# A change to a kernel

A Trainium2 kernel in raw Bass. Each change is traced through the code before it is run; then its result is given, and at the end why.

## The inputs

From the reference program:

~~~python
kernel_name = 'mk_metaformer_d4_conv_nchw256_r2_1d916c'
~~~

The reference program's inputs, by name, type and shape:

~~~text
x: float32 [8, 128, 32, 32]
L0_conv_w_off: float32 [27, 128, 3, 3]
L0_conv_b_off: float32 [27]
L0_conv_w_conv: float32 [128, 1152]
L0_ffn_gate_w: float32 [128, 8]
L0_ffn_gate_b: float32 [8]
L0_ffn_W1: float32 [8, 128, 256]
L0_ffn_b1: float32 [8, 256]
L0_ffn_W2: float32 [8, 256, 128]
L0_ffn_b2: float32 [8, 128]
L1_conv_weight: float32 [128, 128, 3, 3]
L1_conv_bias: float32 [128]
L1_ffn_W_gat: float32 [128, 16]
L1_ffn_att_src: float32 [4, 4]
L1_ffn_att_dst: float32 [4, 4]
L1_ffn_b_gat: float32 [16]
L1_ffn_ln_gamma: float32 [16]
L1_ffn_ln_beta: float32 [16]
L1_ffn_W1: float32 [4, 128, 256]
L1_ffn_b1: float32 [4, 256]
L1_ffn_W2: float32 [4, 256, 128]
L1_ffn_b2: float32 [4, 128]
L1_ffn_edge_index: int32 [2, 524288]
L2_conv_W_in: float32 [128, 512]
L2_conv_conv_w: float32 [256, 1, 4]
L2_conv_conv_b: float32 [256]
L2_conv_W_x: float32 [256, 40]
L2_conv_W_dt: float32 [8, 256]
L2_conv_b_dt: float32 [256]
L2_conv_A_log: float32 [256, 16]
L2_conv_D: float32 [256]
L2_conv_W_out: float32 [256, 128]
L2_ffn_router_w: float32 [8, 128]
L2_ffn_w1: float32 [8, 128, 128]
L2_ffn_b1: float32 [8, 128]
L2_ffn_w2: float32 [8, 128, 128]
L2_ffn_b2: float32 [8, 128]
L3_conv_W: float32 [128, 128, 3, 3]
L3_ffn_gate_w: float32 [128, 8]
L3_ffn_gate_b: float32 [8]
L3_ffn_w1: float32 [8, 128, 512]
L3_ffn_b1: float32 [8, 512]
L3_ffn_w2: float32 [8, 512, 128]
L3_ffn_b2: float32 [8, 128]
~~~

## The kernel

This version passes the check below. Parts that the changes do not touch are left out, as marked.

~~~python
from contextlib import ExitStack
import numpy as np
import concourse.bass as bass
from concourse import mybir
FP32 = mybir.dt.float32
I32 = mybir.dt.int32
U32 = mybir.dt.uint32
BF16 = mybir.dt.bfloat16
ALU = mybir.AluOpType
ACT = mybir.ActivationFunctionType
AX = mybir.AxisListType
P = 128
IMAGES, SIDE = 8, 32
POS = SIDE * SIDE
TOKENS = IMAGES * POS
BLK = 512
BLOCKS = TOKENS // BLK
TILES = TOKENS // P
PADDED = SIDE + 2
TAPS = 9
HUGE = 1.0e30
class Link:
    def __init__(self, eng, sem, base=0, apart=False):
        self.eng, self.sem, self.base, self.n, self.apart = eng, sem, base, 0, apart
    def __call__(self, ins):
        self.n += 1
        ins.then_inc(self.sem, 1)
        self.eng.wait_ge(self.sem, self.base + self.n)
        if self.apart:
            self.eng.nop(nofuse=True)
class Core:
    def __init__(self, nc, a, ctx):
        self.nc, self.a, self.ctx, self.sems = nc, a, ctx, []
        self.x = ctx.enter_context(nc.sbuf_tensor("x_act", [P, TOKENS], FP32))
        self.pad = ctx.enter_context(nc.sbuf_tensor("normed", [P, IMAGES * PADDED * PADDED], FP32))
        self.ident = ctx.enter_context(nc.sbuf_tensor("identity", [P, P], FP32))
        self.ones = ctx.enter_context(nc.sbuf_tensor("ones_row", [1, P], FP32))
        self.mean = ctx.enter_context(nc.sbuf_tensor("mean_matrix", [P, P], FP32))
        self.scores = ctx.enter_context(nc.sbuf_tensor("scores", [P, TILES, 4], FP32))
        self.pair = [ctx.enter_context(nc.psum_tensor(f"banks{i}", [P, 2 * BLK], FP32)) for i in range(4)]
        self.bank = [self.pair[i // 2][:, (i % 2) * BLK:(i % 2 + 1) * BLK] for i in range(8)]
    def sem(self, name):
        self.sems.append(self.nc.alloc_semaphore(name=name))
        return self.sems[-1]
# ... lines 45 to 48 left out
    def image(self, b):
        return self.pad[:, :].rearrange("p (b y x) -> p b y x", b=IMAGES, y=PADDED)[:, b, :, :]
# ... lines 51 to 55 left out
        def _(sp):
            for b in range(IMAGES):
                sp.dma_start(K.x[:, b * POS:(b + 1) * POS], a["x"][b].rearrange("c y x -> c (y x)")).then_inc(x_in, 16)
            sp.dma_start(K.ident[:, :], a["identity"]).then_inc(const, 16)
            sp.wait_ge(x_in, 16 * IMAGES)
            sp.wait_ge(const, 16)
        @block.vector
        def _(dve):
            dve.memset(K.mean[:, :], 1.0 / P)
            dve.memset(K.ones[:, :], 1.0)
# ... lines 66 to 70 left out
        def _(sp):
            for b in range(IMAGES):
                sp.dma_start(a["out"][b].rearrange("c y x -> c (y x)"), K.x[:, b * POS:(b + 1) * POS]).then_inc(stored, 16)
            sp.wait_ge(stored, 16 * IMAGES)
def layernorm(K, tag, eps, padded):
    nc = K.nc
    sem = lambda name: K.sem(f"{tag}_{name}")
# ... lines 78 to 87 left out
    def grid(t):
        return t.rearrange("p (y x) -> p y x", x=SIDE) if padded else t
    with ExitStack() as ctx:
        sq = [ctx.enter_context(nc.sbuf_tensor(f"{tag}_sq{h}", [P, BLK], FP32)) for h in range(TURN)]
        row = ctx.enter_context(nc.sbuf_tensor(f"{tag}_row", [1, TOKENS], FP32))
        deal = ctx.enter_context(nc.sbuf_tensor(f"{tag}_deal", [P, TILES + 1], FP32))
        mean, var, scale = K.bank[0:4], K.bank[4:8], K.bank[0:4]
        with nc.Block() as block:
            @block.sync
            def _(sp):
                sp.wait_ge(row_ready, BLOCKS)
                sp.dma_start(deal[:, 0:TILES], row[:, :].rearrange("o (p t) -> o p t", p=P)).then_inc(dealt, 16)
                sp.wait_ge(inverted, 1)
                sp.dma_start(row[:, :].rearrange("o (p t) -> o p t", p=P), deal[:, 0:TILES]).then_inc(gathered, 16)
# ... lines 102 to 129 left out
            def _(dve):
# ... lines 131 to 135 left out
                with dve.Fori(0, BLOCKS // TURN) as i:
                    for h in range(TURN):
                        dve.wait_ge(mean_ready, i * TURN + h + 1)
                        dve.tensor_tensor(view(i, h), grid(K.x[:, columns(i, h)]), grid(mean[h][:, :]), ALU.subtract).then_inc(centred, 1)
                dve.wait_ge(rooted, 1)
                dve.reciprocal(deal[:, 0:TILES], deal[:, 0:TILES]).then_inc(inverted, 1)
                with dve.Fori(0, BLOCKS // TURN) as i:
                    for h in range(TURN):
                        dve.wait_ge(spread, i * TURN + h + 1)
                        dve.tensor_tensor(view(i, h), view(i, h), grid(scale[h][:, :]), ALU.mult).then_inc(normed, 1)
# ... lines 146 to 149 left out
        last = pe.matmul(out, weights[:, t, :], rhs, start=(t == 0), stop=(t == TAPS - 1))
    return last
def conv_residual(K, tag, weight, bias=None):
    nc = K.nc
    loaded, w_ready, conv_done, added = K.sem(tag + "_w_loaded"), K.sem(tag + "_w_ready"), K.sem(tag + "_conv_done"), K.sem(tag + "_added")
    chain = K.sem(tag + "_chain")
    extreme, reduced = K.sem(tag + "_extreme"), K.sem(tag + "_reduced")
    with ExitStack() as ctx:
        w = ctx.enter_context(nc.sbuf_tensor(tag + "_w", [P, TAPS, P], FP32))
        bt = ctx.enter_context(nc.sbuf_tensor(tag + "_bias", [P, 1], FP32))
        s = ctx.enter_context(nc.sbuf_tensor(tag + "_scales", [P, 8], FP32))
        acc = K.bank[0:2]
        with nc.Block() as block:
            @block.sync
            def _(sp):
                sp.dma_start(w[:, :, :], weight).then_inc(loaded, 16)
                if bias is not None:
                    sp.dma_start(bt[:, :], bias).then_inc(loaded, 16)
            @block.gpsimd
            def _(pool):
                if bias is not None:
                    pool.wait_ge(extreme, 1)
                    pool.partition_all_reduce(s[:, 2:4], s[:, 0:2], P, bass.bass_isa.ReduceOp.max).then_inc(reduced, 1)
            @block.tensor
            def _(pe):
                pe.wait_ge(w_ready, 1)
                with pe.Fori(0, IMAGES) as i:
                    for h in range(2):
                        pe.wait_ge(added, i * 2 + h + 1)
                        conv_taps(pe, K, i, h, acc[h][:, :], w).then_inc(conv_done, 1)
            @block.vector
            def _(dve):
                dve.wait_ge(loaded, 16 if bias is None else 32)
                if bias is None:
                    dve.memset(bt[:, :], 0.0).then_inc(w_ready, 1)
                    dve.wait_ge(w_ready, 1)
                else:
                    link = Link(dve, chain)
                    flat = w[:, :, :].rearrange("p t o -> p (t o)")
                    link(dve.tensor_reduce(s[:, 0:1], flat, AX.X, ALU.max))
                    link(dve.tensor_reduce(s[:, 1:2], flat, AX.X, ALU.min))
                    dve.tensor_scalar(s[:, 1:2], s[:, 1:2], -1.0, None, ALU.mult).then_inc(extreme, 1)
                    dve.wait_ge(reduced, 1)
                    magic = 12582912.0
                    link(dve.tensor_tensor(s[:, 4:5], s[:, 2:3], s[:, 3:4], ALU.add))
                    link(dve.tensor_scalar(s[:, 4:5], s[:, 4:5], 1.0 / 255.0, None, ALU.mult))
                    link(dve.reciprocal(s[:, 6:7], s[:, 4:5]))
                    link(dve.tensor_tensor(s[:, 5:6], s[:, 2:3], s[:, 6:7], ALU.mult))
                    link(dve.tensor_scalar(s[:, 5:6], s[:, 5:6], -1.0, 255.0, ALU.mult, ALU.add))
                    link(dve.tensor_scalar(s[:, 5:6], s[:, 5:6], 0.0, 255.0, ALU.max, ALU.min))
                    link(dve.tensor_scalar(s[:, 5:6], s[:, 5:6], magic, -magic, ALU.add, ALU.add))
                    link(dve.tensor_scalar(flat, flat, s[:, 6:7], s[:, 5:6], ALU.mult, ALU.add))
                    link(dve.tensor_scalar(flat, flat, 0.0, 255.0, ALU.max, ALU.min))
                    link(dve.tensor_scalar(flat, flat, magic, -magic, ALU.add, ALU.add))
                    dve.tensor_scalar(flat, flat, s[:, 5:6], s[:, 4:5], ALU.subtract, ALU.mult).then_inc(w_ready, 1)
                dve.sem_inc(added, 2)
                with dve.Fori(0, IMAGES) as i:
                    for h in range(2):
# ... lines 208 to 363 stand in the diff
    link(dve.tensor_tensor(tmp, v, wide(top), ALU.is_equal))
    link(dve.tensor_tensor(tmp, tmp, idx, ALU.mult))
    link(dve.tensor_reduce(m, tmp, AX.X, ALU.min))
    link(dve.tensor_tensor(hot, idx, wide(m), ALU.is_equal))
def moe(K, tag, E, F, kind, names):
    nc, a = K.nc, K.a
    C = F // P
    STEPS = E * C
    w1d, b1d, w2d, b2d, gwd, gbd = [a[n] if n else None for n in names]
    s = lambda n: K.sem(f"{tag}_{n}")
    loaded = s("loaded")
    R = 3 * E
    with ExitStack() as ctx:
        sb = lambda n, shape, dt=FP32: ctx.enter_context(nc.sbuf_tensor(f"{tag}_{n}", shape, dt))
        gT, g16 = sb("gT", [R, TOKENS]), sb("g16", [R, TOKENS], BF16)
        L = sb("L", [P, TILES, E])
        w1 = sb("w1", [P, E, F])
        b1, b2 = sb("b1", [P, STEPS]), sb("b2", [R, P])
        pick32, pick = sb("pick32", [R, E]), sb("pick", [R, E], BF16)
        wload, w2_in, pick_in, pick_ready = s("weights_in"), s("w2_in"), s("pick_in"), s("pick_ready")
        with ExitStack() as inner:
            sc = lambda n, shape: inner.enter_context(nc.sbuf_tensor(f"{tag}_{n}", shape, FP32))
            gw, gb = sc("gw", [P, E]), sc("gb", [P, E])
            idx, tmp, hot1, hot2, p, p2 = [sc(n, [P, TILES, E]) for n in ("idx", "tmp", "hot1", "hot2", "p", "p2")]
            m, m1, m2, den = [sc(n, [P, TILES]) for n in ("m", "m1", "m2", "den")]
            parts = sc("parts", [P, TILES, 3, E])
            coarse, middle = [inner.enter_context(nc.sbuf_tensor(f"{tag}_{n}", [P, TILES, E], BF16)) for n in ("coarse", "middle")]
            hot3 = sc("hot3", [P, TILES, 3, E]) if kind == "first" else None
            hotT = sc("hotT", [R, TOKENS]) if kind == "first" else None
            zero = sc("zero", [R, 1]) if kind == "first" else None
            logits, shifted, exped, chain = s("logits"), s("shifted"), s("exped"), s("chain")
            gated, turned, copied, idx_in = s("gated"), s("turned"), s("copied"), s("idx_in")
            wide = lambda t: t[:, :].unsqueeze(2).broadcast_to([P, TILES, E])
            turns = [(parts, gT)] + ([(hot3, hotT)] if kind == "first" else [])
            with nc.Block() as block:
                @block.sync
                def _(sp):
                    if kind != "given":
                        sp.dma_start(gw[:, :], gwd).then_inc(loaded, 16)
                    sp.dma_start(idx[:, :, :], a[f"index{E}"]).then_inc(idx_in, 16)
# ... lines 404 to 409 left out
                    sp.dma_start(pick32[:, :], a[f"pick{E}"]).then_inc(pick_in, 16)
                @block.tensor
                def _(pe):
                    if kind != "given":
                        pe.wait_ge(loaded, 16)
                        for t in range(TILES):
                            last = pe.matmul(K.bank[0][:, t * E:(t + 1) * E], K.pad[:, t * P:(t + 1) * P], gw[:, :], start=True, stop=True)
# ... lines 417 to 419 left out
                    for src, _ in turns:
                        for g in range(BLOCKS):
# ... lines 422 to 425 left out
                            last.then_inc(turned, 1)
                            n += 1
                @block.scalar
                def _(act):
                    act.wait_ge(shifted, 1)
                    act.activation(p[:, :, :], tmp[:, :, :], ACT.Exp).then_inc(exped, 1)
                    n = 0
                    for _, dst in turns:
                        for g in range(BLOCKS):
                            act.wait_ge(turned, n + 1)
                            act.copy(dst[:, g * BLK:(g + 1) * BLK], K.bank[1 + n % 2][0:R, :]).then_inc(copied, 1)
                            n += 1
# ... lines 438 to 510 left out
        gate_spread, hid_ready, act_done, hid_gated, y_ready, added, ychain = (
            s("gate_spread"), s("hidden_ready"), s("activated"), s("hidden_gated"), s("y_ready"), s("added"), s("ychain"))
        LAG = 2
        with nc.Block() as block:
            @block.sync
            def _(sp):
                sp.dma_start(w2[:, :, :], w2d.rearrange("e (c f) d -> f (e c) d", f=P)).then_inc(w2_in, 16)
            @block.tensor
            def _(pe):
# ... lines 520 to 522 left out
                with pe.Fori(0, IMAGES) as i:
                    for h in range(2):
                        n = i * 2 + h
                        cols = bass.ds(i * POS + h * BLK, BLK)
# ... lines 527 to 541 left out
            def _(act):
                if kind != "first":
                    act.preload_act_table_set("gelu_and_others")
                act.wait_ge(wload, 16 * 5)
                with act.Fori(0, IMAGES) as i:
                    for h in range(2):
                        n = i * 2 + h
                        for k in range(STEPS):
                            act.wait_ge(hid_ready, n * STEPS + k + 1)
                            act.activation(hid[k % 3][:, :], h_bank[k % 3][:, :], ACT.Relu if kind == "first" else ACT.Gelu, bias=b1[:, k:k + 1]).then_inc(act_done, 1)
            @block.vector
            def _(dve):
# ... lines 554 to 556 left out
                with dve.Fori(0, IMAGES) as i:
                    for h in range(2):
# ... lines 559 to 565 left out
                        blk = K.x[:, bass.ds(i * POS + h * BLK, BLK)]
# ... lines 567 to 584 left out
D_INNER, D_STATE, D_CONV, DT_RANK = 256, 16, 4, 8
# ... lines 586 to 588 left out
DT_ROWS = 96
ROWS = DT_ROWS + DT_RANK
# ... lines 591 to 597 left out
def state_space(K, tag):
    nc, a = K.nc, K.a
    sem = lambda name: K.sem(f"{tag}_{name}")
# ... lines 601 to 605 left out
    loaded, const_ready, diag_ready, chain = sem("loaded"), sem("const_ready"), sem("diag_ready"), sem("chain_act")
    xm_made, conv_made, rows_made, dt_made, gate_made, out_made = [
        sem(n) for n in ("xm_made", "conv_made", "rows_made", "dt_made", "gate_made", "out_made")]
    xm_ready, raw_ready, xs_ready, rows_ready, logged, dt_ready = [
        sem(n) for n in ("xm_ready", "raw_ready", "xs_ready", "rows_ready", "logged", "dt_ready")]
    coarse_ready, remnant_ready, finer_ready, split_done = [sem(n) for n in ("coarse_ready", "remnant_ready", "finer_ready", "split_done")]
    gate_ready, sg_ready, y_gated, out_added = [sem(n) for n in ("gate_ready", "sg_ready", "y_gated", "out_added")]
    rows_stored, dtx_ready, fed, decay_ready, scanned, carried = [
        sem(n) for n in ("rows_stored", "dtx_ready", "fed", "decay_ready", "scanned", "carried")]
    c_spread, weighted_dve, weighted_pool, summed_dve, summed_pool, y_out = [
        sem(n) for n in ("c_spread", "weighted_dve", "weighted_pool", "summed_dve", "summed_pool", "y_out")]
# ... lines 617 to 626 left out
    with ExitStack() as ctx:
        sb = lambda n, shape, dt=FP32: ctx.enter_context(nc.sbuf_tensor(f"{tag}_{n}", shape, dt))
# ... lines 629 to 635 left out
        rest, remnant = sb("rest", [ROWS, POS]), sb("remnant", [DT_ROWS, POS])
        pick = sb("pick", [DT_ROWS, 2 * D_STATE], BF16)
        parts = [sb(f"parts{j}", [DT_ROWS, POS], BF16) for j in range(2)]
# ... lines 639 to 645 left out
        y_bank, c_bank, bank = K.bank[4:6], K.bank[6], K.bank[7]
        both = lambda t: t[:, :].unsqueeze(1).broadcast_to([P, HALVES, BLK])
        piece = lambda c: slice(c * BLK, (c + 1) * BLK)
        grid = lambda t: t.rearrange("p (y x) -> p y x", x=SIDE)
# ... lines 650 to 1048 left out
LANE = 128
CHUNK = P * LANE
EC = EDGES // CHUNK
# ... lines 1052 to 1054 left out
ROW = HEADS * (1 + EXPERTS1)
STATE = HEADS * (2 + EXPERTS1)
NODE_BITS, EDGE_BITS, LANE_BITS = 13, 19, 7
# ... lines 1058 to 1073 left out
    low = 1 << bit
# ... lines 1075 to 1083 left out
        last = dve.tensor_tensor(b[:, :, d, :, 1, :], x, z, ALU.min if d else ALU.max)
# ... lines 1085 to 1087 left out
    sem = lambda name: K.sem(f"{tag}_{name}")
    loaded, steps, turned, moved = sem("edges_loaded"), sem("steps"), sem("turned"), sem("moved")
# ... lines 1090 to 1098 left out
            def _(sp):
                for j in range(2):
                    sp.dma_start(raw[j][:, :], a["L1_ffn_edge_index"][j].rearrange("(p f) -> p f", p=P)).then_inc(loaded, 16)
                sp.dma_start(sign[:, :], a["sort_sign"]).then_inc(loaded, 16)
                sp.wait_ge(zeros_made, 1)
                for table in tables:
                    n, width = EDGES // P // ZERO_ROWS, ZERO_ROWS * table.shape[1]
                    sp.dma_start(table.rearrange("(p n e) f -> p n (e f)", p=P, n=n), zeros[:, 0:width].unsqueeze(1).broadcast_to([P, n, width])).then_inc(cleared, 16)
                sp.wait_ge(cleared, 16 * len(tables))
            @block.gpsimd
            def _(pool):
                pool.memset(zeros, 0.0).then_inc(zeros_made, 1)
# ... lines 1111 to 1141 left out
            def _(act):
                cur, turns = 0, 0
                for what, layout, bit, direction, k in plan:
                    if what == "turn":
                        for q in (2, 3):
                            act.wait_ge(turned, 4 * turns + q + 1)
                            move(act, True, layout, k, q, keys[1 - cur]).then_inc(moved, 1)
                        turns += 1
                    cur = 1 - cur
# ... lines 1151 to 1183 left out
def graph_attention(K, tag):
    nc, a = K.nc, K.a
    sem = lambda name: K.sem(f"{tag}_{name}")
    dram = lambda n, shape: nc.dram_tensor(f"{tag}_{n}", shape, FP32, kind="Internal").ap()
# ... lines 1188 to 1190 left out
    with ExitStack() as ctx:
        sb = lambda n, shape, dt=FP32: ctx.enter_context(nc.sbuf_tensor(f"{tag}_{n}", shape, dt))
        count, first, end = sb("count", [P, TILES]), sb("first", [P, TILES]), sb("end", [P, TILES])
# ... lines 1194 to 1196 left out
        with ExitStack() as outer:
# ... lines 1198 to 1201 left out
            with ExitStack() as inner:
                keys = [inner.enter_context(nc.sbuf_tensor(f"{tag}_keys{j}", [P, COLS], FP32)) for j in range(2)]
# ... lines 1204 to 1211 left out
        sb = lambda n, shape, dt=FP32: ctx.enter_context(K.nc.sbuf_tensor(f"{tag}_{n}", shape, dt))
        self.src_idx, self.dstf, self.node_rows, self.dst_rows = src_idx, dstf, node_rows, dst_rows
        self.idx = [sb(f"idx{j}", [P, LANE + 1], I32) for j in range(2)]
        self.rows = [sb(f"rows{j}", [P, LANE, HEADS, 1 + EXPERTS1]) for j in range(2)]
        self.begin = [sb(f"begin{j}", [P, HEADS]) for j in range(2)]
        self.idx_ready = K.sem(f"{tag}_idx_ready")
        self.rows_in, self.first_in = [[K.sem(f"{tag}_{n}{j}") for j in range(2)] for n in ("rows_in", "first_in")]
# ... lines 1219 to 1222 left out
        pool.indirect_dma_start(out=self.begin[j][:, :], out_offset=None, in_=self.dst_rows,
                                in_offset=bass.IndirectOffsetOnAxis(ap=self.idx[j][:, LANE:LANE + 1], axis=0)).then_inc(self.first_in[j], 16)
# ... lines 1225 to 1231 left out
def count_edges(K, tag, keys, lo, src_idx, dstf, count, first, end, chunks, sources):
    nc, a = K.nc, K.a
    sem = lambda name: K.sem(f"{tag}_{name}")
    chain, loaded, hot_ready, hot_used, bank_free, added, summed = sem("chain"), sem("loaded"), sem("hot_ready"), sem("hot_used"), sem("bank_free"), sem("added"), sem("summed")
    all_ones, counted_real, chunks_known = sem("all_ones"), sem("counted_real"), sem("chunks_known")
    G = 16
# ... lines 1238 to 1240 left out
        sb = lambda n, shape, dt=FP32: ctx.enter_context(nc.sbuf_tensor(f"{tag}_{n}", shape, dt))
        hi = keys
        iota, below = sb("iota", [P, P]), sb("below", [P, P])
        ones, zero = sb("ones", [P, P]), sb("zero", [P, TILES])
# ... lines 1245 to 1249 left out
            def _(sp):
                sp.dma_start(iota[:, :], a["column_number"]).then_inc(loaded, 16)
                sp.dma_start(below[:, :], a["strictly_below"]).then_inc(loaded, 16)
            @block.gpsimd
            def _(pool):
                for j in range(2):
                    pool.wait_ge(sources.idx_ready, j + 1)
                    pool.nop(nofuse=True)
                    sources.gather(pool, j)
# ... lines 1259 to 1329 left out
def node_tables(K, tag, h, asrc, adst, node_rows, dst_rows):
    nc, a = K.nc, K.a
    sem = lambda name: K.sem(f"{tag}_{name}")
    loaded, made, chain, stored = sem("loaded"), sem("made"), sem("chain"), sem("stored")
    HE = HEADS * EXPERTS1
    with ExitStack() as ctx:
        sb = lambda n, shape, dt=FP32: ctx.enter_context(nc.sbuf_tensor(f"{tag}_{n}", shape, dt))
# ... lines 1337 to 1340 left out
            def _(sp):
                sp.dma_start(w[:, :], a["L1_ffn_W_gat"]).then_inc(loaded, 16)
                sp.dma_start(att[:, :, :], a["L1_ffn_att"]).then_inc(loaded, 16)
                sp.wait_ge(chain, 6)
                sp.dma_start(node_rows.rearrange("(t p) f -> p t f", p=P), h[:, :, :, :].rearrange("p t a b -> p t (a b)")).then_inc(stored, 16)
                sp.dma_start(dst_rows.rearrange("(t p) f -> p t f", p=P), adst[:, :, :]).then_inc(stored, 16)
                sp.wait_ge(stored, 16 * 2)
            @block.tensor
            def _(pe):
                pe.wait_ge(loaded, 32)
                for t in range(TILES):
                    last = pe.matmul(K.pair[0][:, t * HE:(t + 1) * HE], K.pad[:, t * P:(t + 1) * P], w[:, :], start=True, stop=True)
                last.then_inc(made, 1)
# ... lines 1354 to 1367 left out
    sem = lambda name: K.sem(f"{tag}_{name}")
    chain, placed = sem("chain"), sem("placed")
    with ExitStack() as ctx:
        t = ctx.enter_context(nc.sbuf_tensor(f"{tag}_t", [P, TILES], FP32))
        idx = ctx.enter_context(nc.sbuf_tensor(f"{tag}_idx", [P, TILES], I32))
        with nc.Block() as block:
            @block.vector
            def _(dve):
                link = Link(dve, chain)
                link(dve.tensor_scalar(t[:, :], count[:, :], 0.0, float(SCAT_SKIP), ALU.is_equal, ALU.mult))
                link(dve.tensor_tensor(idx[:, :], t[:, :], first[:, :], ALU.add))
            @block.gpsimd
            def _(pool):
                pool.wait_ge(chain, 2)
                for n in range(TILES):
                    pool.indirect_dma_start(out=dst_at_start, out_offset=bass.IndirectOffsetOnAxis(ap=idx[:, n:n + 1], axis=0),
                                            in_=adst[:, n, :], in_offset=None, bounds_check=EDGES - 1, oob_is_err=False).then_inc(placed, 16)
                pool.wait_ge(placed, 16 * TILES)
def edge_pass(K, tag, dstf, dst_at_start, edge_rows, runs, chunks, sources):
    nc = K.nc
    sem = lambda name: K.sem(f"{tag}_{name}")
    W = 1 + EXPERTS1
    rows, begin, rows_in, first_in = sources.rows, sources.begin, sources.rows_in, sources.first_in
    start_in, used, chain = [sem("start_in0"), sem("start_in1")], sem("used"), sem("chain")
    exp_in, exp_out, stored = sem("exp_in"), sem("exp_out"), [sem("stored0"), sem("stored1")]
    with ExitStack() as ctx:
        sb = lambda n, shape, dt=FP32: ctx.enter_context(nc.sbuf_tensor(f"{tag}_{n}", shape, dt))
# ... lines 1395 to 1501 left out
    sem = lambda name: K.sem(f"{tag}_{name}")
    turned, taken, chain, exp_in, exp_out, back, laid, stored = (
        sem("turned"), sem("taken"), sem("chain"), sem("exp_in"), sem("exp_out"), sem("back"), sem("laid"), sem("stored"))
# ... lines 1505 to 1507 left out
        top, sums, firsts, lasts = t
# ... lines 1509 to 1564 left out
            def _(sp):
                sp.wait_ge(laid, 2)
                sp.dma_start(run_rows.rearrange("(c p) a -> p c a", p=P), runs[:, :, 0:2, :].rearrange("p c s a -> p c (s a)")).then_inc(stored, 16)
                sp.wait_ge(stored, 16)
def node_scores(K, tag, count, first, end, h, asrc, adst, edge_rows, run_rows):
    nc, a = K.nc, K.a
    sem = lambda name: K.sem(f"{tag}_{name}")
    chain, loaded, idx_ready, ends_in, runs_in, exp_in, exp_out, root_in, root_out = [
        sem(n) for n in ("chain", "loaded", "idx_ready", "ends_in", "runs_in", "exp_in", "exp_out", "root_in", "root_out")]
    W, HE = 1 + EXPERTS1, HEADS * EXPERTS1
    with ExitStack() as ctx:
        sb = lambda n, shape, dt=FP32: ctx.enter_context(nc.sbuf_tensor(f"{tag}_{n}", shape, dt))
# ... lines 1577 to 1585 left out
            def _(sp):
                sp.dma_start(gat[:, :, :], a["L1_ffn_gat"]).then_inc(loaded, 16)
            @block.gpsimd
            def _(pool):
                pool.wait_ge(idx_ready, 2)
                for t in range(TILES):
                    pool.indirect_dma_start(out=er[:, t, :, :].rearrange("p a b -> p (a b)"), out_offset=None, in_=edge_rows,
                                            in_offset=bass.IndirectOffsetOnAxis(ap=end_idx[:, t:t + 1], axis=0)).then_inc(ends_in, 16)
                    pool.indirect_dma_start(out=cr[:, t, :, :, :].rearrange("p s a b -> p (s a b)"), out_offset=None, in_=run_rows,
                                            in_offset=bass.IndirectOffsetOnAxis(ap=run_idx[:, t:t + 1], axis=0)).then_inc(runs_in, 16)
            @block.scalar
            def _(act):
                act.wait_ge(exp_in, 1)
                act.activation(w[:, :, :, :], w[:, :, :, :], ACT.Exp).then_inc(exp_out, 1)
                act.wait_ge(root_in, 1)
                act.activation(stat2[:, :], stat2[:, :], ACT.Sqrt, bias=epsilon[:, 0:1], scale=1.0 / HE).then_inc(root_out, 1)
# ... lines 1602 to 1655 left out
        K = Core(nc, a, ctx)
# ... lines 1657 to 1681 left out
    w_off, b_off = v["L0_conv_w_off"].transpose(1, 2, 3, 0).reshape(P, TAPS, 3 * TAPS), v["L0_conv_b_off"]
# ... lines 1683 to 1685 left out
    for to, src, at in ((DY_ROWS, 0, y), (DX_ROWS, TAPS, x), (MASK_ROWS, 2 * TAPS, 0 * x)):
# ... lines 1687 to 1727 left out
~~~

## The check

Each version is built for the chip and then run in the instruction-level simulator with its race detector on. The run must end, and the outputs must be finite and agree with the reference within bounds. A version can fail by a data race, a semaphore race, a deadlock, NaN or inf, wrong values, a read of memory that it has not written, or a refusal by the build. The simulator fills memory that was never written with NaN and refuses most reads of bytes that still belong to an earlier tile.

## Change 1, to the kernel above

~~~diff
--- before.py
+++ after.py
@@ -208,156 +208,256 @@
                         dve.wait_ge(conv_done, i * 2 + h + 1)
                         blk = K.x[:, bass.ds(i * POS + h * BLK, BLK)]
                         dve.scalar_tensor_tensor(blk, acc[h][:, :], bt[:, 0:1], blk, ALU.add, ALU.add).then_inc(added, 1)
-MASK_ROWS, DY_ROWS, DX_ROWS, OFF_ROWS = 0, 32, 64, 96
+DY_ROWS, DX_ROWS, MASK_ROWS, OFF_ROWS = 0, TAPS, 2 * TAPS, 3 * TAPS
 CHUNKS = POS // P
+ANCHORS = SIDE + 1
+CORNERS = 4
 def deformable(K, tag):
     nc, a = K.nc, K.a
     sem = lambda name: K.sem(f"{tag}_{name}")
-    STEPS = 2 * TAPS
-    LAG = 2
-    ZS = 3
-    ZW = TAPS * P // ZS
-    ZN = CHUNKS * ZS
-    loaded = sem("loaded")
-    img_ready, off_made, off_ready, sig_ready = sem("img_ready"), sem("off_made"), sem("off_ready"), sem("sig_ready")
-    z_made, z_copied = sem("z_made"), [sem("z_copied_scalar"), sem("z_copied_vector")]
-    bc_ready, ax_ready, abs_done, masked = sem("bc_ready"), sem("ax_ready"), sem("abs_done"), sem("masked")
-    coarse_ready, rest_ready, middle_ready, fine_ready, grouped, pick_ready = (
-        sem("coarse_ready"), sem("rest_ready"), sem("middle_ready"), sem("fine_ready"), sem("grouped"), sem("pick_ready"))
-    b_ready, used, added, chain = sem("b_ready"), sem("used"), sem("added"), sem("chain")
+    SLOTS = 4
+    N = IMAGES * CHUNKS
+    HALF = CHUNKS // 2
+    GROUP = 2
+    IMAGE_STORES = 16 * CORNERS * (CHUNKS + 2)
+    GATHERS = 16 * TAPS
+    tables = [nc.dram_tensor(f"{tag}_table{b}", (ANCHORS * ANCHORS, CORNERS * P), FP32, kind="Internal").ap() for b in range(IMAGES)]
+    loaded, zero_made = sem("loaded"), sem("zero_made")
+    img_ready, off_conved, off_flat, off_made, off_taken, masked, idx_ready, weights = (
+        sem("img_ready"), sem("off_conved"), sem("off_flat"), sem("off_made"), sem("off_taken"), sem("masked"), sem("idx_ready"), sem("weights"))
+    tok_turned, tok_out, table_in = sem("tok_turned"), sem("tok_out"), [sem(f"table_in{j}") for j in range(2)]
+    rows_in = [sem(f"rows_in{r}") for r in range(SLOTS)]
+    scaled, low_done, summed, turned, z_out, conved, added, chain = (
+        sem("scaled"), sem("low_done"), sem("summed"), sem("turned"), sem("z_out"), sem("conved"), sem("added"), sem("chain"))
     with ExitStack() as ctx:
-        sb = lambda n, shape: ctx.enter_context(nc.sbuf_tensor(f"{tag}_{n}", shape, FP32))
+        sb = lambda n, shape, dt=FP32: ctx.enter_context(nc.sbuf_tensor(f"{tag}_{n}", shape, dt))
         w_off, w_conv = sb("w_off", [P, TAPS, OFF_ROWS]), sb("w_conv", [P, TAPS * P])
-        b_off, base = sb("b_off", [OFF_ROWS, 1]), sb("base", [OFF_ROWS, POS])
-        neg_qy, neg_qx = sb("neg_qy", [P, CHUNKS]), sb("neg_qx", [P, 1])
-        img, off, z = sb("img", [P, POS]), sb("off", [OFF_ROWS, POS]), sb("z", [P, CHUNKS, TAPS * P])
-        sb16 = lambda n, shape: ctx.enter_context(nc.sbuf_tensor(f"{tag}_{n}", shape, BF16))
-        rest, rows = sb("rest", [OFF_ROWS, POS]), sb16("rows", [3 * 32, 3, POS])
-        parts = [sb16(n, [OFF_ROWS, POS]) for n in ("coarse", "middle", "fine")]
-        pick = sb16("pick", [3 * 32, 32])
-        hats = [sb(f"hats{j}", [P, CHUNKS, BLK]) for j in range(3)]
-        hx = [sb(f"hx{j}", [P, BLK]) for j in range(2)]
-        hxm = [sb(f"hxm{j}", [P, BLK]) for j in range(2)]
-        acc, dy_bank, dx_bank, m_bank = K.bank[0:2], K.bank[2:4], K.bank[4:6], K.bank[6]
-        off_bank = [K.bank[7], K.bank[6]]
-        z_bank = K.bank[2:6]
+        neg_qy, neg_qx, b_off = sb("neg_qy", [P, CHUNKS]), sb("neg_qx", [P, 1]), sb("b_off", [P, OFF_ROWS])
+        base, zero = sb("base", [P, CHUNKS, OFF_ROWS]), sb("zero", [ANCHORS, P])
+        img, flat = sb("img", [P, POS]), sb("flat", [OFF_ROWS, POS])
+        tok = sb("tok", [P, CHUNKS, P])
+        rows = [sb(f"rows{r}", [P, TAPS, CORNERS, P]) for r in range(SLOTS)]
+        sums = [sb(f"sums{j}", [P, TAPS, P]) for j in range(2)]
+        zt = [sb(f"zt{j}", [P, TAPS, GROUP * P]) for j in range(2)]
+        off = sb("off", [P, CHUNKS, OFF_ROWS])
+        mask = sb("mask", [P, CHUNKS, TAPS])
+        clip, near, over, dist = [sb(n, [P, CHUNKS, 2 * TAPS]) for n in ("clip", "near", "over", "dist")]
+        whole = sb("whole", [P, CHUNKS, 2 * TAPS], I32)
+        hat0, hat1 = sb("hat0", [P, CHUNKS, 2 * TAPS]), sb("hat1", [P, CHUNKS, 2 * TAPS])
+        line = sb("line", [P, CHUNKS, TAPS])
+        idx = [sb(f"idx{j}", [P, CHUNKS * TAPS], I32) for j in range(2)]
+        w_top = [sb(f"w_top{j}", [P, CHUNKS, TAPS, 2]) for j in range(2)]
+        eight, ninth = K.pair[0][:, :].rearrange("p (t n) -> p t n", n=P), K.bank[2][:, 0:P]
+        out_bank, tok_bank, off_conv = K.bank[3][:, 0:GROUP * P], K.bank[4], K.bank[5][0:OFF_ROWS, :]
+        off_bank = K.bank[6][:, 0:CHUNKS * OFF_ROWS].rearrange("p (k r) -> p k r", r=OFF_ROWS)
+        w_low = [K.bank[7][:, j * 256:j * 256 + CHUNKS * TAPS * 2].rearrange("p (k t x) -> p k t x", t=TAPS, x=2) for j in range(2)]
         with nc.Block() as block:
             @block.sync
             def _(sp):
                 for to, src in ((w_off, "L0_conv_w_off"), (w_conv, "L0_conv_w_conv")):
                     sp.dma_start(to[:, :, :] if to is w_off else to[:, :], a[src]).then_inc(loaded, 16)
-                for to, src in ((b_off, "L0_conv_b_off"), (base, "position_rows"), (neg_qy, "neg_qy"), (neg_qx, "neg_qx")):
+                for to, src in ((neg_qy, "neg_qy"), (neg_qx, "neg_qx")):
                     sp.dma_start(to[:, :], a[src]).then_inc(loaded, 16)
-                with sp.Fori(0, IMAGES) as i:
-                    sp.wait_ge(fine_ready, i + 1)
-                    sp.wait_ge(used, i * STEPS + 3)
-                    for q in range(3):
-                        for m in range(3):
-                            sp.dma_start(rows[32 * m:32 * m + 32, q, :], parts[m][32 * q:32 * q + 32, :]).then_inc(grouped, 16)
+                sp.dma_start(b_off[:, :], a["L0_conv_b_off"].rearrange("r o -> o r").broadcast_to([P, OFF_ROWS])).then_inc(loaded, 16)
+                sp.wait_ge(zero_made, 1)
+                for b in range(IMAGES):
+                    grid = tables[b].rearrange("(y x) (c d) -> y x c d", x=ANCHORS, d=P)
+                    for c in range(CORNERS):
+                        dy, dx = c // 2, c % 2
+                        sp.dma_start(grid[dy * SIDE, :, c, :], zero[:, :]).then_inc(table_in[b % 2], 16)
+                        sp.dma_start(grid[1 - dy:1 - dy + SIDE, dx * SIDE, c, :], zero[0:SIDE, :]).then_inc(table_in[b % 2], 16)
+                    for q in range(HALF):
+                        sp.wait_ge(tok_out, b * HALF + q + 1)
+                        for k in (2 * q, 2 * q + 1):
+                            for c in range(CORNERS):
+                                y0, x0 = 4 * k + 1 - c // 2, 1 - c % 2
+                                sp.dma_start(grid[y0:y0 + 4, x0:x0 + SIDE, c, :], tok[:, k, :]).then_inc(table_in[b % 2], 16)
+            @block.gpsimd
+            def _(pool):
+                pool.memset(zero[:, :], 0.0).then_inc(zero_made, 1)
+                for n in range(N):
+                    b, k, r = n // CHUNKS, n % CHUNKS, n % SLOTS
+                    if k == 0:
+                        pool.wait_ge(idx_ready, b + 1)
+                        pool.wait_ge(table_in[b % 2], (b // 2 + 1) * IMAGE_STORES)
+                    if n >= SLOTS:
+                        pool.wait_ge(summed, n - SLOTS + 1)
+                    pool.nop(nofuse=True)
+                    for t in range(TAPS):
+                        pool.indirect_dma_start(out=rows[r][:, t, :, :].rearrange("p c d -> p (c d)"), out_offset=None, in_=tables[b],
+                                                in_offset=bass.IndirectOffsetOnAxis(ap=idx[b % 2][:, k * TAPS + t:k * TAPS + t + 1], axis=0)).then_inc(rows_in[r], 16)
             @block.tensor
             def _(pe):
-                pe.wait_ge(loaded, 96)
-                pe.wait_ge(pick_ready, 3)
-                pe.sem_inc(used, 3)
-                with pe.Fori(0, IMAGES) as i:
-                    pe.wait_ge(abs_done, i * STEPS + 2)
-                    pe.wait_ge(masked, i * STEPS)
-                    pe.nop()
-                    for h in range(2):
-                        for t in range(TAPS):
-                            rhs = K.image(i)[:, 16 * h + t // 3:16 * h + t // 3 + 16, t % 3:t % 3 + SIDE]
-                            last = pe.matmul(off_bank[h][0:OFF_ROWS, :], w_off[:, t, :], rhs, start=(t == 0), stop=(t == TAPS - 1))
-                        last.then_inc(off_made, 1)
-                    pe.wait_ge(img_ready, i + 1)
-                    for k in range(ZN):
-                        if k >= 4:
-                            pe.wait_ge(z_copied[k % 2], i * (ZN // 2) + k // 2 - 1)
-                        c, j = k // ZS, k % ZS
-                        pe.matmul(z_bank[k % 4][:, 0:ZW], img[:, c * P:(c + 1) * P], w_conv[:, j * ZW:(j + 1) * ZW], start=True, stop=True).then_inc(z_made, 1)
+                def offsets(b, h):
+                    if h or b:
+                        pe.wait_ge(off_flat, 2 * b + h)
+                    for t in range(TAPS):
+                        at = K.image(b)[:, 16 * h + t // 3:16 * h + t // 3 + 16, t % 3:t % 3 + SIDE]
+                        last = pe.matmul(off_conv, w_off[:, t, :], at, start=(t == 0), stop=(t == TAPS - 1))
+                    last.then_inc(off_conved, 1)
+                def turn_offsets(b, h):
+                    pe.wait_ge(off_flat, 2 * b + h + 1)
+                    if b:
+                        pe.wait_ge(off_taken, b)
+                    for k in range(HALF):
+                        at = (h * HALF + k) * P
+                        last = pe.transpose(off_bank[:, h * HALF + k, :], flat[:, at:at + P], K.ident[0:OFF_ROWS, 0:OFF_ROWS])
+                    last.then_inc(off_made, 1)
+                def front(b, q):
+                    if q in (1, 2):
+                        turn_offsets(b, q - 1)
+                    if q in (0, 1):
+                        offsets(b, q)
+                    if q == 0:
+                        pe.wait_ge(img_ready, b + 1)
+                    if b * HALF + q:
+                        pe.wait_ge(tok_out, b * HALF + q)
                     for j in range(2):
-                        pe.wait_ge(z_copied[j], (i + 1) * (ZN // 2))
-                    pe.wait_ge(grouped, (i + 1) * (16 * 9))
-                    for s in range(STEPS + LAG):
-                        if s < STEPS:
-                            h, t = s // TAPS, s % TAPS
-                            cols = slice(h * BLK, (h + 1) * BLK)
-                            pe.wait_ge(abs_done, i * STEPS + s + 1)
-                            pe.wait_ge(masked, i * STEPS + s)
-                            for row, bank in ((DX_ROWS, dx_bank[s % 2]), (MASK_ROWS, m_bank), (DY_ROWS, dy_bank[s % 2])):
-                                last = pe.matmul(bank[:, :], pick[:, t:t + 1].broadcast_to([3 * 32, P]), rows[:, row // 32, cols], start=True, stop=True)
-                            last.then_inc(bc_ready, 1)
-                        if s >= LAG:
-                            m = s - LAG
-                            h, t = m // TAPS, m % TAPS
-                            if t == 0:
-                                pe.wait_ge(added, i * 2 + h + 1)
-                            pe.wait_ge(b_ready, i * STEPS + m + 1)
-                            for c in range(CHUNKS):
-                                last = pe.matmul(acc[h][:, :], z[:, c, t * P:(t + 1) * P], hats[m % 3][:, c, :], start=(t == 0 and c == 0), stop=(t == TAPS - 1 and c == CHUNKS - 1))
-                            last.then_inc(used, 1)
+                        at = (2 * q + j) * P
+                        last = pe.transpose(tok_bank[:, j * P:(j + 1) * P], img[:, at:at + P], K.ident[:, :])
+                    last.then_inc(tok_turned, 1)
+                def contract(h):
+                    pe.wait_ge(z_out, GROUP * h + GROUP)
+                    if h:
+                        pe.wait_ge(added, h)
+                    for t in range(TAPS):
+                        last = pe.matmul(out_bank, w_conv[:, t * P:(t + 1) * P], zt[h % 2][:, t, :], start=(t == 0), stop=(t == TAPS - 1))
+                    last.then_inc(conved, 1)
+                pe.wait_ge(loaded, 80)
+                for q in range(HALF):
+                    front(0, q)
+                for n in range(N):
+                    b, k = n // CHUNKS, n % CHUNKS
+                    if k < HALF and b + 1 < IMAGES:
+                        front(b + 1, k)
+                    pe.wait_ge(summed, n + 1)
+                    if n:
+                        pe.wait_ge(z_out, n)
+                    for t in range(TAPS):
+                        to = eight[:, t, :] if t < TAPS - 1 else ninth
+                        last = pe.transpose(to, sums[n % 2][:, t, :], K.ident[:, :])
+                    last.then_inc(turned, 1)
+                    if n % GROUP == 0 and n:
+                        contract(n // GROUP - 1)
+                contract(N // GROUP - 1)
             @block.scalar
             def _(act):
-                act.wait_ge(loaded, 96)
                 act.preload_act_table_set("sigmoid_and_others")
-                act.sem_inc(abs_done, 2)
-                with act.Fori(0, IMAGES) as i:
-                    act.wait_ge(off_ready, i * 2 + 2)
-                    act.activation(off[MASK_ROWS:MASK_ROWS + TAPS, :], off[MASK_ROWS:MASK_ROWS + TAPS, :], ACT.Sigmoid).then_inc(sig_ready, 1)
-                    act.wait_ge(sig_ready, i + 1)
-                    act.wait_ge(grouped, i * (16 * 9))
-                    act.copy(parts[0][:, :], off[:, :]).then_inc(coarse_ready, 1)
-                    for k in range(0, ZN, 2):
-                        if k == ZN // 4:
-                            act.wait_ge(rest_ready, i + 1)
-                            act.copy(parts[1][:, :], rest[:, :]).then_inc(middle_ready, 1)
-                        c, j = k // ZS, k % ZS
-                        act.wait_ge(z_made, i * ZN + k + 1)
-                        act.copy(z[:, c, j * ZW:(j + 1) * ZW], z_bank[k % 4][:, 0:ZW]).then_inc(z_copied[0], 1)
-                    for s in range(STEPS):
-                        act.wait_ge(bc_ready, i * STEPS + s + 1)
-                        act.wait_ge(used, i * STEPS + s + 1)
-                        act.activation(hx[s % 2][:, :], dx_bank[s % 2][:, :], ACT.Abs, bias=neg_qx[:, 0:1]).then_inc(ax_ready, 1)
-                        for c in range(CHUNKS):
-                            last = act.activation(hats[s % 3][:, c, :], dy_bank[s % 2][:, :], ACT.Abs, bias=neg_qy[:, c:c + 1])
-                        last.then_inc(abs_done, 1)
+                def tokens(b, q):
+                    if q in (0, 1):
+                        act.wait_ge(off_conved, 2 * b + q + 1)
+                        if b and q == 0:
+                            act.wait_ge(off_made, 2 * b)
+                        act.copy(flat[:, q * BLK:(q + 1) * BLK], off_conv).then_inc(off_flat, 1)
+                    act.wait_ge(tok_turned, b * HALF + q + 1)
+                    if b and q == 0:
+                        act.wait_ge(table_in[(b - 1) % 2], ((b - 1) // 2 + 1) * IMAGE_STORES)
+                    act.copy(tok[:, 2 * q:2 * q + 2, :].rearrange("p k c -> p (k c)"), tok_bank[:, 0:2 * P]).then_inc(tok_out, 1)
+                def masks(b):
+                    act.wait_ge(off_taken, b + 1)
+                    if b:
+                        act.wait_ge(weights, b)
+                    act.activation(mask[:, :, :], off[:, :, MASK_ROWS:MASK_ROWS + TAPS], ACT.Sigmoid).then_inc(masked, 1)
+                def turned_out(n):
+                    h = n // GROUP
+                    act.wait_ge(turned, n + 1)
+                    if h >= 2:
+                        act.wait_ge(conved, h - 1)
+                    at = slice((n % GROUP) * P, (n % GROUP + 1) * P)
+                    act.copy(zt[h % 2][:, 0:TAPS - 1, at], eight)
+                    act.copy(zt[h % 2][:, TAPS - 1, at], ninth).then_inc(z_out, 1)
+                for q in range(HALF):
+                    tokens(0, q)
+                masks(0)
+                for n in range(N):
+                    b, k, r = n // CHUNKS, n % CHUNKS, n % SLOTS
+                    if k < HALF and b + 1 < IMAGES:
+                        tokens(b + 1, k)
+                    if k == HALF + 1 and b + 1 < IMAGES:
+                        masks(b + 1)
+                    if k == 0:
+                        act.wait_ge(weights, b + 1)
+                    act.wait_ge(rows_in[r], (n // SLOTS + 1) * GATHERS)
+                    for t in range(TAPS):
+                        for x in range(2):
+                            last = act.mul(rows[r][:, t, x, :], rows[r][:, t, x, :], w_top[b % 2][:, k, t, x:x + 1])
+                    last.then_inc(scaled, 1)
+                    if n:
+                        turned_out(n - 1)
+                turned_out(N - 1)
             @block.vector
             def _(dve):
-                dve.wait_ge(loaded, 96)
-                dve.sem_inc(added, 2)
-                for m in range(3):
-                    dve.tensor_copy(pick[32 * m:32 * m + 32, :], K.ident[32 * m:32 * m + 32, 32 * m:32 * m + 32]).then_inc(pick_ready, 1)
-                def residual(i, h):
-                    dve.wait_ge(used, i * STEPS + (h + 1) * TAPS + 3)
-                    blk = K.x[:, bass.ds(i * POS + h * BLK, BLK)]
-                    dve.tensor_tensor(blk, blk, acc[h][:, :], ALU.add).then_inc(added, 1)
-                with dve.Fori(0, IMAGES) as i:
-                    link = Link(dve, chain, i * 2 * STEPS)
-                    dve.tensor_copy(img[:, :].rearrange("p (y x) -> p y x", x=SIDE), K.image(i)[:, 1:1 + SIDE, 1:1 + SIDE]).then_inc(img_ready, 1)
-                    for h in range(2):
-                        cols = slice(h * BLK, (h + 1) * BLK)
-                        dve.wait_ge(off_made, i * 2 + h + 1)
-                        dve.scalar_tensor_tensor(off[:, cols], off_bank[h][0:OFF_ROWS, :], b_off[:, 0:1], base[:, cols], ALU.add, ALU.add).then_inc(off_ready, 1)
-                    dve.wait_ge(coarse_ready, i + 1)
-                    dve.tensor_tensor(rest[:, :], off[:, :], parts[0][:, :], ALU.subtract).then_inc(rest_ready, 1)
-                    dve.wait_ge(middle_ready, i + 1)
-                    dve.tensor_tensor(parts[2][:, :], rest[:, :], parts[1][:, :], ALU.subtract).then_inc(fine_ready, 1)
-                    for k in range(1, ZN, 2):
-                        c, j = k // ZS, k % ZS
-                        dve.wait_ge(z_made, i * ZN + k + 1)
-                        dve.tensor_copy(z[:, c, j * ZW:(j + 1) * ZW], z_bank[k % 4][:, 0:ZW]).then_inc(z_copied[1], 1)
-                    for s in range(STEPS):
-                        j = s % 2
-                        dve.wait_ge(ax_ready, i * STEPS + s + 1)
-                        link(dve.tensor_scalar(hx[j][:, :], hx[j][:, :], -1.0, 0.0, ALU.add, ALU.min))
-                        dve.wait_ge(b_ready, i * STEPS + s)
-                        dve.tensor_tensor(hxm[j][:, :], hx[j][:, :], m_bank[:, :], ALU.mult).then_inc(masked, 1)
-                        dve.wait_ge(masked, i * STEPS + s + 1)
-                        dve.wait_ge(abs_done, i * STEPS + s + 3)
-                        link(dve.tensor_scalar(hats[s % 3][:, :, :], hats[s % 3][:, :, :], -1.0, 0.0, ALU.add, ALU.min))
-                        dve.tensor_tensor(hats[s % 3][:, :, :], hats[s % 3][:, :, :], hxm[j][:, :].unsqueeze(1).broadcast_to([P, CHUNKS, BLK]), ALU.mult).then_inc(b_ready, 1)
-                        if s == TAPS:
-                            residual(i, 0)
-                    residual(i, 1)
+                link = Link(dve, chain)
+                def take_image(b):
+                    if b:
+                        dve.wait_ge(tok_turned, b * HALF)
+                    dve.tensor_copy(img[:, :].rearrange("p (y x) -> p y x", x=SIDE), K.image(b)[:, 1:1 + SIDE, 1:1 + SIDE]).then_inc(img_ready, 1)
+                take_image(0)
+                dve.wait_ge(loaded, 80)
+                dve.tensor_scalar(base[:, :, DY_ROWS:DY_ROWS + TAPS], neg_qy[:, :].unsqueeze(2).broadcast_to([P, CHUNKS, TAPS]), -1.0, None, ALU.mult)
+                dve.tensor_scalar(base[:, :, DX_ROWS:DX_ROWS + TAPS], neg_qx[:, :].unsqueeze(2).broadcast_to([P, CHUNKS, TAPS]), -1.0, None, ALU.mult)
+                link(dve.memset(base[:, :, MASK_ROWS:MASK_ROWS + TAPS], 0.0))
+                link(dve.tensor_tensor(base[:, :, :], base[:, :, :], b_off[:, :].unsqueeze(1).broadcast_to([P, CHUNKS, OFF_ROWS]), ALU.add))
+                def places(b):
+                    j = b % 2
+                    at = off[:, :, 0:2 * TAPS]
+                    y, x = slice(DY_ROWS, DY_ROWS + TAPS), slice(DX_ROWS, DX_ROWS + TAPS)
+                    dve.wait_ge(off_made, 2 * b + 2)
+                    if b:
+                        dve.wait_ge(masked, b)
+                    dve.tensor_tensor(off[:, :, :], off_bank, base[:, :, :], ALU.add).then_inc(off_taken, 1)
+                    dve.wait_ge(off_taken, b + 1)
+                    link(dve.tensor_scalar(clip[:, :, :], at, -2.0, float(SIDE + 1), ALU.max, ALU.min))
+                    link(dve.tensor_copy(whole[:, :, :], clip[:, :, :]))
+                    link(dve.tensor_copy(near[:, :, :], whole[:, :, :]))
+                    link(dve.tensor_tensor(over[:, :, :], near[:, :, :], clip[:, :, :], ALU.is_gt))
+                    link(dve.tensor_tensor(near[:, :, :], near[:, :, :], over[:, :, :], ALU.subtract))
+                    link(dve.tensor_scalar(near[:, :, :], near[:, :, :], -1.0, float(SIDE - 1), ALU.max, ALU.min))
+                    link(dve.scalar_tensor_tensor(line[:, :, :], near[:, :, y], float(ANCHORS), near[:, :, x], ALU.mult, ALU.add))
+                    if b >= 2:
+                        dve.wait_ge(rows_in[SLOTS - 1], (b - 1) * (CHUNKS // SLOTS) * GATHERS)
+                    first = float(ANCHORS + 1)
+                    dve.tensor_scalar(idx[j][:, :].rearrange("p (k t) -> p k t", t=TAPS), line[:, :, :], first, None, ALU.add).then_inc(idx_ready, 1)
+                    link(dve.tensor_tensor(dist[:, :, :], at, near[:, :, :], ALU.subtract))
+                    dve.scalar_tensor_tensor(hat0[:, :, :], dist[:, :, :], -1.0, dist[:, :, :], ALU.mult, ALU.max)
+                    link(dve.tensor_scalar(over[:, :, :], dist[:, :, :], -1.0, None, ALU.add))
+                    dve.tensor_scalar(hat0[:, :, :], hat0[:, :, :], -1.0, 0.0, ALU.add, ALU.min)
+                    link(dve.scalar_tensor_tensor(hat1[:, :, :], over[:, :, :], -1.0, over[:, :, :], ALU.mult, ALU.max))
+                    link(dve.tensor_scalar(hat1[:, :, :], hat1[:, :, :], -1.0, 0.0, ALU.add, ALU.min))
+                    dve.wait_ge(masked, b + 1)
+                    dve.tensor_tensor(hat0[:, :, y], hat0[:, :, y], mask[:, :, :], ALU.mult)
+                    link(dve.tensor_tensor(hat1[:, :, y], hat1[:, :, y], mask[:, :, :], ALU.mult))
+                    if b >= 2:
+                        dve.wait_ge(scaled, (b - 1) * CHUNKS)
+                    for to, hy in ((w_top[j][:, :, :, :], hat0), (w_low[j], hat1)):
+                        for n, hx in enumerate((hat0, hat1)):
+                            last = dve.tensor_tensor(to[:, :, :, n], hy[:, :, y], hx[:, :, x], ALU.mult)
+                    last.then_inc(weights, 1)
+                def residual(h):
+                    dve.wait_ge(conved, h + 1)
+                    blk = K.x[:, h * GROUP * P:(h + 1) * GROUP * P]
+                    dve.tensor_tensor(blk, blk, out_bank, ALU.add).then_inc(added, 1)
+                places(0)
+                take_image(1)
+                for n in range(N):
+                    b, k, r = n // CHUNKS, n % CHUNKS, n % SLOTS
+                    if k == 0:
+                        dve.wait_ge(weights, b + 1)
+                    dve.wait_ge(rows_in[r], (n // SLOTS + 1) * GATHERS)
+                    low = rows[r][:, :, 2:4, :]
+                    dve.tensor_tensor(low, low, w_low[b % 2][:, k, :, :].unsqueeze(3).broadcast_to([P, TAPS, 2, P]), ALU.mult).then_inc(low_done, 1)
+                    dve.wait_ge(low_done, n + 1)
+                    dve.wait_ge(scaled, n + 1)
+                    if n >= 2:
+                        dve.wait_ge(turned, n - 1)
+                    dve.tensor_reduce(sums[n % 2][:, :, :], rows[r][:, :, :, :].rearrange("p t c d -> p t d c"), AX.X, ALU.add).then_inc(summed, 1)
+                    if k == HALF and b + 1 < IMAGES:
+                        places(b + 1)
+                        if b + 2 < IMAGES:
+                            take_image(b + 2)
+                    if n % GROUP == 1 and n > GROUP:
+                        residual(n // GROUP - 1)
+                residual(N // GROUP - 1)
 def first_match(dve, link, hot, v, top, idx, tmp, m):
     n = v.shape[2]
     wide = lambda t: t.unsqueeze(2).broadcast_to([P, v.shape[1], n])
~~~

### Trace

1. The diff is one large hunk, in these parts:
- Row constants: `DY_ROWS, DX_ROWS, MASK_ROWS, OFF_ROWS` become 0, 9, 18, 27. `ANCHORS` = 33 and `CORNERS` = 4 are new.
- DRAM: eight `tables[b]`, each [1089, 512].
- SBUF: four `rows`, two `sums`, two `zt`, plus `tok`, `flat`, `off`, index and weight tiles.
- PSUM: banks 0-1 `eight`, 2 `ninth`, 3 `out_bank`, 4 `tok_bank`, 5 `off_conv`, 6 `off_bank`, 7 `w_low`.
- Queues: SP stores tables, Pool gathers, PE convolves, transposes and contracts, ACT copies and scales the upper corners, DVE computes places and lower corners. `position_rows`, the bf16 split and the hats go.

2. Space. Core: 32768 + 36992 + 3·512 + 1024 = 72320 bytes. New tiles: weights and small ones 7100, `img`/`flat`/`tok` 12288, `rows` 4·18432 = 73728, `sums` 9216, `zt` 18432, the rest about 7200. The sum is near 200284 against about 212992, so it fits by some 12 KiB.

3. Table layout. Corner c=(dy,dx) of anchor (ay,ax) must hold pixel (ay-1+dy, ax-1+dx). `y0, x0 = 4 * k + 1 - c // 2, 1 - c % 2` does that. Is any border unwritten? For dy=0, row 0 is zeroed; for dy=1, row 32. The column store covers `1 - dy:1 - dy + SIDE` at `dx * SIDE`. All 33·33 anchors are covered for every corner, without overlap. `tok[:, k, :]` is [128,128] into [4,32,128]. Element order agrees (token p is row p//32, column p%32) and dim 0 carries the partitions. An unequal-rank DMA already stands in `deal[:, 0:TILES]` against [1,128,64], though there the extra dim is 1; the builder's treatment of 128 against 4·32 is not shown.

4. Indices. `near` is floor clamped to -1..31, so index = 33·y + x + 34 runs from 0 to 1088: inside 1089 rows. Does the int conversion need a known rounding? `over` = near > clip subtracts one, which repairs nearest rounding as well as truncation. Coordinates outside give min(|d|-1,0)=0, and the hat product of two negatives is positive.

5. Store counts. Per image there are 8 zero stores and 32 pixel stores: 40·16 = 640 = `IMAGE_STORES`. Could image 2's increments meet the wait for image 0's 640? SP reaches image 2 only after `tok_out` 8, and ACT's first copy of image 1 into `tok` waits for `table_in[0]` ≥ 640. The order is therefore forced, and later images repeat it. The same wait protects `tok` from being overwritten under its DMAs.

6. Gather slots. Nine gathers add 144 per trip; n=0 waits for 144 on slot 0, n=36 for 1440, n=63 for 2304 on slot 3. Refill n waits `summed` ≥ n-3, and the reduce of n-4 follows both `scaled` and `low_done`. Each slot has one batch in flight. ACT writes corners 0-1, DVE corners 2-3: disjoint bytes. `idx[j]` is rewritten for image b during image b-1, chunk 4, when DVE has already waited for every gather of image b-2.

7. PE/ACT/DVE ring. `sums[n%2]` is rewritten after `turned` ≥ n-1, so transpose n-2 is done. `eight` and `ninth` are rewritten after `z_out` ≥ n; that increment is on the second of two ACT copies. Does it cover the first? ScalarE's queue is strict FIFO and both run on it; the old hats loop marked only its last activation in the same manner. `zt[h%2]` waits `conved` ≥ h-1. `out_bank` waits `added` ≥ h. At n=2 PE runs `contract(0)` needing `z_out` 2, from ACT at its trip 2; DVE's `residual(0)` is at n=3. At the end, `contract(31)` needs 64, supplied by `turned_out(63)`, and `residual(31)` closes.

8. Possible cycle at image change. At n=8b PE's `front(b+1, 0)` needs `img_ready` b+2, made by `take_image(b+1)` half an image earlier (or before the loop when b=0). ACT's `tokens(b+1, 0)` needs the stores of image b, whose tokens are already out. DVE's `places(b+1)` at k=4 needs `off_made` 2b+4, from `front(b+1, 2)`. It then publishes `off_taken` before waiting `masked`; ACT reaches `masks(b+1)` at k=5 after `turned_out(8b+3)`, which needs only `summed` 8b+4, already issued. No cycle forms. Prologue: `places(0)` needs `off_made` 2 and `masked` 1, both given by the four initial fronts and `masks(0)`.

9. PSUM neighbours. Bank 6: PE rewrites after `off_taken` b; DVE reads after both halves. Bank 5 alternates by `off_flat`, bank 4 by `tok_out`. Bank 7 is DVE only. The Trainium skill allows VectorE one tensor input from PSUM; `low` with `w_low`, `off_bank` with `base`, and `blk` with `out_bank` each have one. Writes there are fp32. No bank has two engines unordered.

10. DVE hazards within `places`. `hat0` (first write) is unlinked, but the linked `over` stands behind it in the same queue before `hat0` is read. The same holds for the two unlinked `base` writes ahead of the linked memset, and for the mask multiplies. The skill describes the queue as strict FIFO; the linked wait stands in between. `w_top` is rewritten after `scaled` ≥ (b-1)·8.

11. Values. Old coordinates were conv + bias + `position_rows`; now pixel coordinates from `-neg_qy` and `-neg_qx` plus bias. Is a tap shift lost? The host lines defining `y` and `x` are left out, so it cannot be settled here. The host loop uses the constants by name with sources 0, 9, 18, so the row order follows the new layout. `loaded` is 5·16 = 80, agreeing. Weight orientation: `w_conv` slice as lhsT contracts input channels, matching its former use as rhs against `img`.

12. Nothing printed breaks ordering, bounds or space. The riskiest access is the gather from `tables[b]`, closed by the wait on `table_in` at full `IMAGE_STORES` and by step 5's ordering. Residual doubts are the unseen tap base (wrong values) and the reshaping DMA (refusal). The forecast is a pass.

Verdict before the run: it passes the check (chance of passing: 75 in 100).

### Result

The version passed the check. It also gave the right result on a Trainium2 chip.

## Why change 1 passed

A near version deadlocked:

~~~text
DeadlockException: Deadlock detected!
simulate(): machine quiescent with 5 timeline(s) still parked — deadlock:
  Core 0: ACT waits for DVE, DVE waits for ACT.
  The program has branches, so an instruction said to be still to come may never run.
  Core 0: ACT is stuck at I-4215 (EventSemaphore, just before kernel.py:360): l0c_off_taken (Sem120) is 1 and must be >= 2. DVE I-5790 (TensorTensor, kernel.py:408) would add 1, but comes 3 instructions after I-5786, where DVE is stuck; 6 more instructions would add to it.
[cut]
~~~

From that version to this one:

~~~diff
--- before.py
+++ after.py
@@ -374,5 +374,5 @@
                     if k < HALF and b + 1 < IMAGES:
                         tokens(b + 1, k)
-                    if k == HALF and b + 1 < IMAGES:
+                    if k == HALF + 1 and b + 1 < IMAGES:
                         masks(b + 1)
                     if k == 0:
~~~

The easiest place to break was the ACT/DVE handshake at mid-image. DVE runs `places(b + 1)`, which raises `off_taken`, only after the reduce of its trip k = 4. That trip first executes `dve.wait_ge(scaled, n + 1)`, which ACT satisfies by scaling chunk 4. ACT's `masks(b + 1)` begins with `act.wait_ge(off_taken, b + 1)`, the argument there being the new image. It must therefore come after ACT's own chunk 4 scaling.

`if k == HALF + 1 and b + 1 < IMAGES:` places it at k = 5, so `scaled` has its increment for chunk 4 and DVE can go on.

The near version tested `k == HALF`. In image 0, at n = 4, ACT waited for `off_taken` ≥ 2 before scaling. The message shows exactly that: the count is 1, and ACT and DVE wait for each other. DVE's stuck instruction is likely the wait for `scaled` ≥ 5; the message does not name its semaphore. The increment it would reach, on a TensorTensor, is the `off` addition in `places(1)`.

The deciding rule comes from the code: each queue takes its instructions in written order, so a wait must not precede the same queue's increment that the other engine needs first. The message confirms it.

The trace in hindsight. The forecast was right. Step 8 decided it: it put `masks(b+1)` at k=5 and found no cycle, but never named DVE's wait for `scaled` 8b+5, which ACT's trip 4 supplies.

Step 8 has two false phrases. "needs only `summed` 8b+4": `turned_out(8b+3)` waits for `turned` 8b+4 and, for b ≥ 1, `conved` 4b. "publishes `off_taken` before waiting `masked`": `places(b+1)` first waits for `masked` b+1, met by `masks(b)`. Neither makes a cycle.

Step 4's "Coordinates outside give min(|d|-1,0)=0" is false near the edge: at 32.5 `near` is 31 and `hat1` is -0.5. The zeroed border of the table, which holds pixel 32, makes that term zero.

Recounted and correct: 200284 bytes, 40 stores adding 640 per image, a count of 2304 on the last slot, indices 0 to 1088.

Step 11 rested on left-out host lines, step 3 on unshown builder treatment. The result settles both: the reshaping store was accepted, and values agreed in the simulator and on the chip.

To carry over. When per-image work is moved into a software-pipelined loop across two engines, check at each trip that a wait on the other engine's new-image increment comes after every increment of its own queue that the other engine needs to get there.
